# A change to a kernel

A Trainium2 kernel in raw Bass. Each change is traced through the code before it is run; then its result is given, and at the end why.

## The inputs

From the reference program:

~~~python
kernel_name = 'mk_xattn_ffn_d1_seqx_r4_ab06d1'
~~~

The reference program's inputs, by name, type and shape:

~~~text
x: float32 [4, 1024, 256]
ctx_1024: float32 [4, 64, 256]
mask_Bx1xSxS2_ik1: int32 [4, 1, 1024, 64]
L0_xattn_Wq: float32 [256, 256]
L0_xattn_bq: float32 [256]
L0_xattn_Wk: float32 [256, 16]
L0_xattn_bk: float32 [16]
L0_xattn_Wv: float32 [256, 16]
L0_xattn_bv: float32 [16]
L0_xattn_Wo: float32 [256, 256]
L0_xattn_bo: float32 [256]
L0_ffn_mix_kernel: float32 [3, 256]
L0_ffn_W1: float32 [9, 256, 64]
L0_ffn_b1: float32 [9, 64]
L0_ffn_W2: float32 [9, 64, 256]
L0_ffn_b2: float32 [9, 256]
L0_ffn_Wo1: float32 [256, 64]
L0_ffn_bo1: float32 [64]
L0_ffn_Wo2: float32 [64, 9]
L0_ffn_bo2: float32 [9]
L0_ffn_gamma: float32 [256]
L0_ffn_beta: float32 [256]
~~~

## The kernel

This version passes the check below. Parts that the changes do not touch are left out, as marked.

~~~python
from contextlib import ExitStack
import numpy as np
import concourse.bass as bass
from concourse import mybir
F32 = mybir.dt.float32
F32R = mybir.dt.float32r
BF16 = mybir.dt.bfloat16
I32 = mybir.dt.int32
ALU = mybir.AluOpType
ACT = mybir.ActivationFunctionType
AX = mybir.AxisListType
P = 128
B, S, D = 4, 1024, 256
SK = 64
H, DK = 16, 16
NPATH, DM = 9, 64
CH = 512
# ... lines 18 to 46 stand in the diff
        for k in range(NT):
            at = C_BC + P * (m * NT + k)
            c[:, at:at + P] = r == 32 * k + 8 * m + np.arange(P)[None, :] // DK
    c[:, C_VM:C_VM + 32] = r // 64 == np.arange(32)[None, :] // DK
    c[:, C_IO:C_IO + NPATH] = np.arange(NPATH) - NPATH
    return c
def layer_program(nc, x, ctx, mask, Wq, bq, Wk, bk, Wv, bv, Wo, bo, mixk, W1, b1, W2, b2,
                  Wo1, bo1, Wo2, bo2, gamma, beta, consts, out):
    with ExitStack() as stack:
        def sb(name, shape, dt=F32):
            return stack.enter_context(nc.sbuf_tensor(name, shape, dt))
        def sem(name):
# ... lines 59 to 65 stand in the diff
        wo = sb("wo", [P, KD, D])
        wo2 = sb("wo2", [P, NPATH])
        wk = sb("wk", [P, KD, DK])
        wk8 = sb("wk8", [P, KD, P])
        wv = sb("wv", [P, KD, DK])
        bqs = sb("bqs", [P, KD])
        bks = sb("bks", [P, 1])
        bvs = sb("bvs", [P, DK])
        bos, gms, bts = sb("bos", [P, D]), sb("gms", [P, D]), sb("bts", [P, D])
        b1s = sb("b1s", [P, NM])
        bo2s = sb("bo2s", [P, NPATH])
        mks = sb("mks", [P, 3, KD])
# ... lines 78 to 90 stand in the diff
                    sb(f"va{n}", [P, NT]), sb(f"vb{n}", [P, NT]), sb(f"ve{n}", [P, NT]), sb(f"rs{n}", [P, NT]))
# ... lines 92 to 107 stand in the diff
        rD = sb("rD", [P, P])
        osb = sb("osb", [P, KD, CH])
# ... lines 110 to 112 left out
        xm = sb("xm", [P, KD, CH])
        xmh, xml = sb("xmh", [P, KD, S], F32R), sb("xml", [P, KD, S], F32R)
# ... lines 115 to 126 stand in the diff
        gidx = sb("gidx", [P, NT])
        oh = sb("oh", [P, NT, NPATH + 1], BF16)
        x1b = sb("x1b", [P, NT, D])
        xh2f = sb("xh2f", [P, NT, D])
# ... lines 131 to 146 stand in the diff
        s_ln1v, s_ln1r, s_ln1b, s_ln1 = sem("ln1_var"), sem("ln1_rstd"), sem("ln1_bias"), sem("ln1_done")
        s_ln2s, s_ln2h, s_ln2p = sem("ln2_stats"), sem("ln2_halves"), sem("ln2_var_parts")
        s_ln2v, s_ln2r, s_ln2 = sem("ln2_var"), sem("ln2_rstd"), sem("ln2_done")
        s_ln3s, s_ln3h, s_ln3p = sem("ln3_stats"), sem("ln3_halves"), sem("ln3_var_parts")
# ... lines 151 to 162 stand in the diff
        s_wo, s_x1 = sem("wo_in_psum"), sem("x1_done")
        s_x2p, s_x2T = sem("x2T_in_psum"), sem("x2T_copied")
# ... lines 165 to 175 left out
        def at(b, per_row, n):
            return b * per_row + n
# ... lines 178 to 185 stand in the diff
            return vec.rearrange("(o n) -> o n", o=1).broadcast_to([parts, n])
        NFA, NFV, NU = NM, NM + 3, 2 * NM + 3
# ... lines 188 to 196 left out
        class Usual(Path):
            uses = ["h0", "h4", "h1", "gate", "h2", "h3", "rep0", "rep1", "rep2", "rep3", "rep4", "w2a", "w2b"]
            by_act = [u in ("h4", "h0", "h1", "h2", "h3") for u in uses]
            first = 1
# ... lines 201 to 215 left out
        class Last(Path):
            uses = ["h4", "h0", "h1", "gate", "h2", "h3", "rep0", "rep1", "rep2", "rep3", "rep4", "w2a", "w2b"]
            banks = {"h4": 4, "h0": 0, "h1": 1, "h2": 2, "h3": 3, "gate": 5, "rep0": 0, "rep1": 1, "rep2": 2, "rep3": 3,
                     "rep4": 4, "w2a": 5, "w2b": 0}
            first = 0
# ... lines 221 to 223 left out
            def bank(self, j, use):
                return self.banks[use]
            def h(self, m, rows=slice(0, P)):
                return e[rows, m, :]
# ... lines 228 to 236 stand in the diff
        last_y = xin[:, 1]
        def rows_of(m):
            return P if m < 4 else DM + NPATH
        block = stack.enter_context(nc.Block())
        @block.sync
# ... lines 242 to 264 stand in the diff
                sp.dma_start(xin[:, j], xr[:, b + 1, j]).then_inc(s_x[j], 16)
                sp.wait_ge(s_mb, at(b, NJ, j + 1))
                sp.dma_start(min_[:, j], mr[:, b + 1, j]).then_inc(s_m[j], 16)
            def store(b, j):
                sp.wait_ge(s_yo, 1 + at(b, NJ, j + 1))
# ... lines 270 to 286 stand in the diff
                for c in range(KD):
                    load(w1_32[:, c, 0:NPATH * DM].rearrange("p (n m) -> p n m", n=NPATH),
                         W1[:, c * P:(c + 1) * P, :].rearrange("n p m -> p n m"), s_wf)
                load(w1_32[:, :, NPATH * DM:], Wo1.rearrange("(c p) m -> p c m", p=P), s_wf)
                load(w2_32[:, 0:4, :], W2[0:8].rearrange("(t a) m d -> (a m) t d", a=2), s_wf)
# ... lines 292 to 294 left out
                load(b1s[:, 0:4], b1[0:8].rearrange("(t a) m -> (a m) t", a=2), s_wf)
                load(b1s[0:DM, 4:5], b1[8].rearrange("(m o) -> m o", o=1), s_wf)
                load(b1s[DM:, 4:5], bo1.rearrange("(m o) -> m o", o=1), s_wf)
                load(bo2s[:, :], row_broadcast(bo2, NPATH), s_wf)
# ... lines 299 to 311 stand in the diff
            row(B - 1, True, False)
            store(B - 1, 0)
            for half in range(2):
                sp.wait_ge(s_lyo, half + 1)
                h = slice(2 * half, 2 * half + 2)
                sp.dma_start(outr[:, B - 1, 1, h], last_y[:, h, :]).then_inc(s_out[1], 16)
            sp.wait_ge(s_out[0], 16 * B)
            sp.wait_ge(s_out[1], 16 + 16 * (B - 1) + 32)
        @block.tensor
        def _(pe):
# ... lines 322 to 325 left out
            def third_pass(out_, lhs, rhs):
                for k in range(KD):
                    mm = nc.tensor.matmul(out_, lhs(k), rhs(k), start=False, stop=(k == KD - 1))
                return mm
            def context_transposed():
                pe.wait_ge(s_ident, 16)
                pe.wait_ge(s_ctx, 16)
                for b in range(B):
                    for k in range(KD):
                        i = (k * B + b) * SK
                        mm = nc.tensor.transpose(ps[:, 3, i:i + SK], ctx_in[:, b, k * P:(k + 1) * P], ident[0:SK, 0:SK])
                mm.then_inc(s_setup_pe, 1)
            def keys():
                pe.wait_ge(s_setup_v, 2)
                pe.wait_ge(s_wk, 16 * WK_LOADS)
                for k in range(KD):
                    mm = nc.tensor.matmul(ps[:, 4, 0:B * SK].rearrange("p (b s) -> p b s", b=B), wk8[:, k, :],
                                          ctxT[:, k, :, 0, :], start=(k == 0), stop=(k == KD - 1))
                mm.then_inc(s_setup_pe, 1)
            def values():
                for b in range(B):
                    for k in range(KD):
                        mm = nc.tensor.matmul(ps[:, 1, b * DK:(b + 1) * DK], ctxT[:, k, b, :, :], wv[:, k, :],
                                              start=(k == 0), stop=(k == KD - 1))
                mm.then_inc(s_setup_pe, 1)
            def t1(b, j, bank):
# ... lines 352 to 362 stand in the diff
                    for k in range(NT):
                        mm = nc.tensor.transpose(ps[:, bank + c, k * P:(k + 1) * P], xh1[:, k, c * P:(c + 1) * P], ident)
# ... lines 365 to 422 stand in the diff
                    pe.wait_ge(s_e, at(b, NJ * 4, j * 4 + 2 * half + 2))
                    for p in range(4):
                        mm = nc.tensor.matmul(ps[32 * p:32 * p + 32, half, :], vd[:, :], e[:, 4 * half + p, :],
                                              start=True, stop=True)
                mm.then_inc(s_o, 1)
                for p in range(NPAIR):
                    for k in range(NT):
                        mm = nc.tensor.matmul(ps[32 * k:32 * k + 32, 2, 0:P], cst[:, C_E + 32 * p:C_E + 32 * p + 32],
                                              e[:, p, k * P:(k + 1) * P], start=(p == 0), stop=(p == NPAIR - 1))
                mm.then_inc(s_dn, 1)
            def spread(b, j):
                pe.wait_ge(s_rd, at(b, NJ, j + 1))
                for c in range(KD):
                    for k in range(NT):
                        w = C_BC + (c * NT + k) * P
                        mm = nc.tensor.matmul(ps[:, 4 + c, k * P:(k + 1) * P], cst[:, w:w + P], rD[:, :],
                                              start=True, stop=True)
                mm.then_inc(s_bc, 1)
            def project_out(b, j, tiles):
# ... lines 442 to 444 left out
                for k in tiles:
                    for c in range(KD):
                        mm = nc.tensor.matmul(ps[:, k // 2, (k % 2) * D:(k % 2 + 1) * D], osb[:, c, k * P:(k + 1) * P],
                                              wo[:, c, :], start=(c == 0), stop=(c == KD - 1))
                mm.then_inc(s_wo, 1)
            def t2(b, j, front):
# ... lines 451 to 453 left out
                for c in range(KD):
                    for k in range(NT):
                        mm = nc.tensor.transpose(ps[:, c, k * P:(k + 1) * P], xh2[:, j, k, c * P:(c + 1) * P], ident)
# ... lines 457 to 487 left out
            def gate(b, j, L=usual):
                o = take_slot(b, j, "gate", L)
                pe.wait_ge(L.s_fa, L.read_by_act(b, j, L.tanh))
                for k in range(NT):
                    mm = nc.tensor.matmul(o[:, k * NPATH:(k + 1) * NPATH], thT[DM:, k * P:(k + 1) * P],
                                          wo2[DM:, :], start=True, stop=True)
                mm.then_inc(L.s_f, 1)
            def rep(b, j, m, L=usual):
# ... lines 496 to 498 left out
                for k in range(NT):
                    ks = slice(k * P, (k + 1) * P)
                    for a in range(2):
# ... lines 502 to 510 stand in the diff
                if k % 2 == 0 and terms == "hi":
                    take_slot(b, j, ("w2a", "w2b")[k // 2], L)
                o = ps[:, L.bank(j, ("w2a", "w2b")[k // 2]), (k % 2) * D:(k % 2 + 1) * D]
                ks = slice(k * P, (k + 1) * P)
                for m in range(NM):
                    r = rows_of(m)
                    if terms == "hi":
                        if k == 0:
                            pe.wait_ge(L.s_hh, L.count(b, j, NM, m + 1))
                        nc.tensor.matmul(o, L.hi(m, r)[:, ks], w2h[0:r, m, :], start=(m == 0), stop=False)
                        nc.tensor.matmul(o, L.hi(m, r)[:, ks], w2l[0:r, m, :], start=False, stop=False)
                    else:
                        if k == 0:
                            pe.wait_ge(L.s_hl, L.first + L.count(b, j, NM, m + 1))
                        mm = nc.tensor.matmul(o, L.lo(m, r)[:, ks], w2h[0:r, m, :], start=False, stop=(m == NM - 1))
                if k % 2 == 1 and terms == "lo":
                    mm.then_inc(L.s_f, 1)
# ... lines 528 to 531 left out
            def step(n, front, f, after):
# ... lines 533 to 541 stand in the diff
                    w1(*f, 1)
# ... lines 543 to 585 left out
                if after and f:
# ... lines 587 to 597 stand in the diff
            step((0, 0), (0, 1), None, (1, 0))
# ... lines 599 to 629 left out
        def _(act):
            def load(dst, src, s):
                act.dma_start(dst, src).then_inc(s, 16)
# ... lines 633 to 639 left out
            def wq_high():
                act.wait_ge(s_wq, 32)
                nc.scalar.activation(wqh[:, :, :], wq32, ACT.Copy).then_inc(s_wqh, 1)
            def split_ffn_weights():
                act.wait_ge(s_wf, 16 * WF_LOADS)
                nc.scalar.activation(w1h[:, :, :], w1_32, ACT.Copy).then_inc(s_w1h, 1)
# ... lines 646 to 671 stand in the diff
                    act.wait_ge(s_st, at(b, NJ * NPAIR, j * NPAIR + 2 * i + 2))
                    bank = 2 + 2 * (i % 2)
                    nc.scalar.activation(e[:, 2 * i:2 * i + 2, :], ps[:, bank:bank + 2, :], ACT.Exp).then_inc(s_e, 1)
            def pv_copy(b, j):
                act.wait_ge(s_o, at(b, NJ, j + 1))
                act.wait_ge(s_wo, at(b, 2 * NJ, 2 * j))
                nc.scalar.activation(osb[:, :, :], ps[:, 0:2, :], ACT.Copy).then_inc(s_osb, 1)
            def copy_t2(b, j):
                act.wait_ge(s_xm, at(b, NJ * KD, 0))
                for c in range(KD):
                    act.wait_ge(s_x2p, at(b, NJ * KD, j * KD + c + 1))
                    nc.scalar.activation(x2T[:, c, 1 + j * CH:1 + (j + 1) * CH], ps[:, c, :], ACT.Copy).then_inc(s_x2T, 1)
            def layernorm1_apply(b, j):
                act.wait_ge(s_xTp, at(b, NJ * KD, j * KD))
                act.wait_ge(s_ln1b, at(b, NJ, j + 1))
                for k in range(NT):
                    a = nc.scalar.activation(xh1[:, k, :], xin[:, j, k, :], ACT.Identity,
                                             bias=ln1[5][:, k:k + 1], scale=ln1[7][:, k:k + 1])
# ... lines 690 to 698 left out
            def hidden(b, j, m, L=usual):
# ... lines 700 to 709 left out
                else:
                    nc.scalar.activation(L.h(m), ps[:, bank, :], ACT.Identity, bias=b1s[:, m:m + 1]).then_inc(L.s_fa, 1)
            def keep_xh2(b, j):
                act.wait_ge(s_yg, 1 + at(b, NJ, j))
                nc.scalar.activation(xh2f[:, :, :], xh2[:, j], ACT.Copy).then_inc(s_xh2f, 1)
            def selected_hi(b, j, m, L=usual):
                act.wait_ge(L.s_fv, L.read_by_dve(b, j, m + 2))
                r = rows_of(m)
                nc.scalar.activation(L.hi(m, r), L.selected(m, r), ACT.Copy).then_inc(L.s_hh, 1)
            def step(n, front, f, after):
                if n:
                    softmax_exp(*n)
# ... lines 722 to 728 stand in the diff
                if n and not front:
# ... lines 730 to 754 left out
                if n and not front:
                    mixed_hi(n[0], 0, CH - 1)
                if after and f:
                    copies_t1(*after, 0)
            act.wait_ge(s_init, 1)
# ... lines 760 to 766 stand in the diff
            act.wait_ge(s_w1l, 1)
            act.wait_ge(s_w2l, 1)
            act.wait_ge(s_ones, 1)
            with act.Fori(1, B - 1) as r:
# ... lines 771 to 795 left out
        def _(dve):
# ... lines 797 to 801 left out
            def transposed_context_copied():
# ... lines 803 to 805 left out
                ins.then_inc(s_setup_v, 1)
            def key_weights_repeated():
                dve.wait_ge(s_wk, 16 * WK_LOADS)
                v.tensor_copy(wk8[:, :, :].rearrange("p c (h d) -> p c h d", h=8),
                              wk[:, :, :].rearrange("p c (h d) -> p c h d", h=1).broadcast_to([P, KD, 8, DK])).then_inc(s_setup_v, 1)
            def keys():
# ... lines 812 to 835 stand in the diff
            def ffn_weights_lo():
                dve.wait_ge(s_w1h, 1)
                v.tensor_tensor(w1l[:, :, :], w1_32, w1h[:, :, :].bitcast(F32), ALU.subtract).then_inc(s_w1l, 1)
# ... lines 839 to 841 left out
                v.tensor_tensor(w2l[0:r, 4, :], w2_32[0:r, 4, :], w2h[0:r, 4, :].bitcast(F32),
                                ALU.subtract).then_inc(s_w2l, 1)
                dve.wait_ge(s_w2l, 1)
                v.memset(hs[DM:, 4, :], 1.0).then_inc(s_ones, 1)
# ... lines 846 to 864 left out
            def variance(ln, sems, count, stats_count, sign=1.0):
                st, su, dm, mu, va, vb, ve, _ = ln
# ... lines 867 to 885 left out
            def layernorm1_stats(b, j):
# ... lines 887 to 891 left out
                v.tensor_scalar(mb[:, :, :, :], min_[:, j].rearrange("p k (a s) -> p k a s", a=1).broadcast_to([P, NT, 2, SK]),
                                0, MASKED, ALU.is_equal, ALU.mult).then_inc(s_mb, 1)
            def x_lo(b, j, bank):
                dve.wait_ge(s_qp, at(b, NJ * KD, j * KD))
                for c in range(KD):
# ... lines 897 to 922 stand in the diff
            def attn_normalise(b, j):
                dve.wait_ge(s_bc, at(b, NJ, j + 1))
                dve.wait_ge(s_osb, at(b, NJ, j + 1))
                v.tensor_tensor(osb[:, :, :], osb[:, :, :], ps[:, 4:6, :], ALU.mult).then_inc(s_oT, 1)
            def x1_stats(b, j, half):
# ... lines 928 to 931 left out
                v.tensor_tensor(x1[:, j, h, :], ps[:, half, :].rearrange("p (k d) -> p k d", d=D), x1[:, j, h, :],
                                ALU.add).then_inc(s_x1, 1)
# ... lines 934 to 1000 left out
            def residual(b, j, half, L=usual):
# ... lines 1002 to 1008 left out
                v.tensor_tensor(x, x, ps[:, L.bank(j, use), :].rearrange("p (k d) -> p k d", d=D), ALU.add).then_inc(L.s_fv, 1)
# ... lines 1010 to 1018 left out
            def step(n, front, f, after):
# ... lines 1020 to 1027 stand in the diff
                    early_mix(n[0])
                if f:
# ... lines 1030 to 1041 left out
                if f:
# ... lines 1043 to 1049 left out
                    if front:
                        take_max(*front, 2, banks)
                    if n:
# ... lines 1053 to 1068 stand in the diff
                if f:
                    residual(*f, 0)
# ... lines 1071 to 1083 left out
                if n and n[1] == NJ - 1 and front:
                    if not f:
                        dve.wait_ge(s_wf, 16 * WF_LOADS)
                    mix(n[0], 0)
# ... lines 1088 to 1098 stand in the diff
            values()
            step(None, (0, 0), None, (0, 1))
# ... lines 1101 to 1142 left out
            last_finish(B - 1, 1)
        @block.gpsimd
# ... lines 1145 to 1175 stand in the diff
                                cst[:, C_VM:C_VM + 32].rearrange("p (h d) -> p h d", h=2), ALU.mult).then_inc(s_km, 1)
# ... lines 1177 to 1179 left out
            def rstd1(b, j):
# ... lines 1181 to 1183 left out
                g.tensor_tensor(ln1[5][:, :], ln1[3][:, :], ln1[7][:, :], ALU.mult).then_inc(s_ln1b, 1)
# ... lines 1185 to 1212 left out
            def step(n, front, f, after):
# ... lines 1214 to 1230 left out
                if f:
# ... lines 1232 to 1241 stand in the diff
            pool.wait_ge(s_wf, 16 * WF_LOADS)
            step((0, 1), (1, 0), None, (1, 1))
            with pool.Fori(1, B - 1) as r:
# ... lines 1245 to 1250 left out
            g.tensor_tensor(x1[:, 1], x1[:, 1], bts[:, :].rearrange("p (k d) -> p k d", k=1).broadcast_to([P, NT, D]),
                            ALU.add).then_inc(s_lx1b, 1)
# ... lines 1253 to 1273 left out
~~~

## The check

Each version is built for the chip and then run in the instruction-level simulator with its race detector on. The run must end, and the outputs must be finite and agree with the reference within bounds. A version can fail by a data race, a semaphore race, a deadlock, NaN or inf, wrong values, a read of memory that it has not written, or a refusal by the build. The simulator fills memory that was never written with NaN and refuses most reads of bytes that still belong to an earlier tile. The race detector takes semaphore waits and drains, with what follows from them, as order. Queue order serves between TensorE's matmuls and transposes, except in the row-tile case below; on another engine it does not order a compute instruction's write after an earlier compute instruction's read, whatever the distance. It also counts as data races, when nothing orders them, two engines on one PSUM bank and 32-partition quadrant, reads included; two matmuls from different row tiles of one tiling mode into one bank and quadrant; and two Pool instructions in which different Q7 cores both read or both write the same 16 partitions, the cores being counted from each operand's start partition. A wait on an engine's compute instruction covers its earlier compute instructions. Most reads of SBUF or PSUM bytes last written under another tensor's name are refused, padding included.

## Change 1, to the kernel above

~~~diff
--- before.py
+++ after.py
@@ -18,29 +18,37 @@
 NJ = S // CH
 NT = CH // P
 KD = D // P
-NQ = 4
 NPAIR = H // 2
 NM = 5
 EPS = 1e-5
 MASKED = -float(2.0 ** 100)
 C_ID = 0
-C_D4 = C_ID + P
-C_IDK = C_D4 + 4 * SK
-C_SEL = C_IDK + 4 * SK
-C_E = C_SEL + NQ * 4 * SK
+C_IB = C_ID + P
+C_D4 = C_IB + P // 2
+C_D2 = C_D4 + 4 * SK
+C_MI = C_D2 + 2 * SK
+C_SM = C_MI + CH // 2
+C_E = C_SM + 2 * P // 2
 C_BC = C_E + NPAIR * 32
 C_VM = C_BC + KD * NT * P
 C_IO = C_VM + 32
 C_N = C_IO + NPATH
+def as_bf16(ones, word=0x3F80):
+    return np.where(ones, word, 0).astype(np.uint16).view(np.float32)
+def max_column(h):
+    return h % 8 // 4 * 8 + h // 8 * 4 + h % 4
 def constants():
     c = np.zeros((P, C_N), np.float32)
     r = np.arange(P)[:, None]
     hk = np.arange(4 * SK)[None, :]
     c[:, C_ID:C_ID + P] = np.eye(P)
+    c[:, C_IB:C_IB + P // 2] = as_bf16(np.eye(P))
     c[:, C_D4:C_D4 + 4 * SK] = (r % 64) // DK == hk // SK
-    c[:, C_IDK:C_IDK + 4 * SK] = r % 64 == hk % SK
-    for q in range(NQ):
-        c[:, C_SEL + q * 4 * SK:C_SEL + (q + 1) * 4 * SK] = (r % 64 < 32) & (r % 16 == 4 * q + hk // SK)
+    c[:, C_D2:C_D2 + 2 * SK] = (r % 32) // DK == hk[:, :2 * SK] // SK
+    c[:, C_MI:C_MI + CH // 2] = as_bf16(r % SK == np.arange(CH)[None, :] % SK)
+    for t in range(2):
+        head = 8 * t + 2 * (r // 32) + np.arange(2 * SK)[None, :] // SK
+        c[:, C_SM + t * SK:C_SM + (t + 1) * SK] = as_bf16(r % 16 == max_column(head), 0xBF80)
     for p in range(NPAIR):
         c[:, C_E + 32 * p:C_E + 32 * p + 32] = np.arange(32)[None, :] % 16 == 2 * p + r // 64
     for m in range(KD):
@@ -59,7 +67,6 @@
             return stack.enter_context(nc.semaphore(name))
         stack.enter_context(nc.allow_non_contiguous_dma("biases, one value per partition"))
         cst = sb("cst", [P, C_N])
-        ident_b = sb("ident_b", [P, P], BF16)
         wqh, wql = sb("wqh", [P, KD, D], F32R), sb("wql", [P, KD, D], F32R)
         w1h, w1l = sb("w1h", [P, KD, NM * P], F32R), sb("w1l", [P, KD, NM * P], F32R)
         w2h, w2l = sb("w2h", [P, NM, D], F32R), sb("w2l", [P, NM, D], F32R)
@@ -78,13 +85,10 @@
         tables = sb("tables", [P, 4])
         spare = sb("spare", [P, 4])
         halfneg = sb("halfneg", [P, NT])
-        khi = sb("khi", [P, B, SK], F32R)
-        klo = sb("klo", [P, B, SK])
         krep = sb("krep", [P, B, SK])
         vall = sb("vall", [P, B, DK])
-        kmh = sb("kmh", [P, 2, 4 * SK], F32R)
-        kml = sb("kml", [P, 2, 4 * SK], F32R)
-        kms = sb("kms", [P, NQ, 4 * SK], F32R)
+        kmx = sb("kmx", [P, 4 * SK], F32R)
+        kst = sb("kst", [P, 2 * SK])
         vd = sb("vd", [P, 2 * DK])
         def ln_buffers(n):
             return (sb(f"st{n}", [P, NT, 2, 3]), sb(f"su{n}", [P, NT, 3]), sb(f"dm{n}", [P, NT]), sb(f"mu{n}", [P, NT]),
@@ -92,16 +96,17 @@
         xin = sb("xin", [P, NJ, NT, D])
         min_ = sb("min_", [P, NJ, NT, SK], I32)
         mb = sb("mb", [P, NT, 2, SK], BF16)
-        mT = sb("mT", [P, CH])
+        mT = sb("mT", [P, NJ, CH], BF16)
         ln1 = ln_buffers("1")
         ln2 = ln_buffers("2")
         ln3 = ln_buffers("3")
         xh1 = sb("xh1", [P, NT, D])
         xTh, xTl = sb("xTh", [P, KD, CH], F32R), sb("xTl", [P, KD, CH], F32R)
-        qh = sb("qh", [P, NQ, CH], F32R)
-        ql = sb("ql", [P, NQ, CH], F32R)
+        q = sb("q", [P, KD, CH])
+        qr = sb("qr", [P, KD, CH], F32R)
         mx = sb("mx", [P, NT, H])
-        nm = sb("nm", [P, NT, 2 * H], F32R)
+        nm = sb("nm", [P, NT, 4, 2 * H], BF16)
+        nmT = sb("nmT", [P, CH], BF16)
         e = sb("e", [P, NPAIR, CH])
         ctx_in = e[0:SK, 0:2, :].rearrange("p a (b d) -> p (a b) d", d=D)
         ctxT = e[:, 2:4, :].rearrange("p c (b a s) -> p c b a s", b=B, a=2)
@@ -115,12 +120,12 @@
         hs = sb("hs", [P, NM, CH])
         h4s = sb("h4s", [P, CH])
         hmh, hml = sb("hmh", [P, NM, CH], F32R), sb("hml", [P, NM, CH], F32R)
+        lhh, lhl = sb("lhh", [P, NM - 1, CH], F32R), sb("lhl", [P, NM - 1, CH], F32R)
         wq32 = h4s[:, :].rearrange("p (c n) -> p c n", c=KD)
         hs_flat = hs[:, :, :].rearrange("p m t -> p (m t)")
         w1_32 = hs_flat[:, 0:KD * NM * P].rearrange("p (c n) -> p c n", c=KD)
         w2_32 = hs_flat[:, KD * NM * P:KD * NM * P + NM * D].rearrange("p (m n) -> p m n", m=NM)
         thT = sb("thT", [P, CH])
-        nmT = thT[0:32, :]
         gs = sb("gs", [P, NT, NPATH])
         gmax = sb("gmax", [P, NT])
         cand = sb("cand", [P, NT, NPATH])
@@ -131,16 +136,19 @@
         y = sb("y", [P, NT, D])
         ps = stack.enter_context(nc.psum_tensor("ps", [P, 8, CH], F32))
         ident = cst[:, C_ID:C_ID + P]
-        ps_b = ps[:, 2, 0:CH // 2].bitcast(BF16)
+        ident_b = cst[:, C_IB:C_IB + P // 2].bitcast(BF16)
+        mask_ident = cst[:, C_MI:C_MI + CH // 2].bitcast(BF16)
+        max_rows = cst[:, C_SM:C_SM + 2 * SK].bitcast(BF16)
+        def bf16_bank(bank):
+            return ps[:, bank, 0:CH // 2].bitcast(BF16)
         s_ident, s_rows, s_cst = sem("identity_loaded"), sem("score_constants_loaded"), sem("other_constants_loaded")
         s_ctx, s_wk, s_wq = sem("context_loaded"), sem("key_value_weights_loaded"), sem("wq_loaded")
         s_wo_in, s_wf = sem("wo_loaded"), sem("ffn_weights_loaded")
         s_x = [sem(f"x_loaded{j}") for j in range(NJ)]
         s_m = [sem(f"mask_loaded{j}") for j in range(NJ)]
-        s_init, s_kc = sem("memsets_done"), sem("constant_rows_placed")
+        s_init = sem("memsets_done")
         s_wqh, s_wql, s_w1h, s_w1l = sem("wq_hi"), sem("wq_lo"), sem("w1_hi"), sem("w1_lo")
         s_w2h, s_w2l, s_ones = sem("w2_hi"), sem("w2_lo"), sem("b2_selector_ones")
-        s_id = sem("identity_in_bf16")
         s_setup_pe, s_setup_v = sem("setup_products"), sem("setup_copies")
         s_km = sem("score_operands_built")
         s_ln1s, s_ln1h, s_ln1p = sem("ln1_stats"), sem("ln1_halves"), sem("ln1_var_parts")
@@ -151,12 +159,11 @@
         s_ln3v, s_ln3r, s_ln3 = sem("ln3_var"), sem("ln3_rstd"), sem("ln3_done")
         s_mb, s_xb = sem("mask_bias"), sem("x_plus_bo")
         s_mTp, s_mT = sem("maskT_in_psum"), sem("maskT_copied")
-        s_mrow = sem("mask_rows_placed")
         s_xTp, s_xTh, s_xTl = sem("xT_in_psum"), sem("xT_hi"), sem("xT_lo")
-        s_qp, s_qh, s_ql = sem("q_in_psum"), sem("q_hi"), sem("q_lo")
+        s_qp, s_q, s_qr = sem("q_in_psum"), sem("q_copied"), sem("q_rounded")
         s_sn, s_mx = sem("scores_for_max"), sem("max_taken")
         s_nmh, s_nm = sem("negmax_hi"), sem("negmax_split")
-        s_nTp, s_nT, s_nrow = sem("negmaxT_in_psum"), sem("negmaxT_copied"), sem("negmax_rows_placed")
+        s_nTp, s_nT = sem("negmaxT_in_psum"), sem("negmaxT_copied")
         s_st, s_e = sem("scoresT_in_psum"), sem("exp_done")
         s_o, s_dn, s_osb = sem("pv_in_psum"), sem("denominators_in_psum"), sem("pv_copied")
         s_rd, s_bc, s_oT = sem("denominators_inverted"), sem("inverse_spread"), sem("attn_normalised")
@@ -178,8 +185,10 @@
         xr = x.rearrange("b (j k p) d -> p b j k d", p=P, k=NT)
         outr = out.rearrange("b (j k p) d -> p b j k d", p=P, k=NT)
         mr = mask.rearrange("b o (j k p) s -> p (b o) j k s", p=P, k=NT)
-        def halves(par):
-            return (slice(0, 64), slice(64, 128)) if par == 0 else (slice(64, 128), slice(0, 64))
+        def quarter(g):
+            return slice(32 * g, 32 * g + 32)
+        def half_rows(a):
+            return slice(64 * a, 64 * a + 64)
         def banks_for_max(n, f):
             return (6, 2) if n and not f else (2, 4)
         def row_broadcast(vec, n, parts=P):
@@ -228,9 +237,9 @@
             def selected(self, m, r):
                 return e[0:r, m, :] if m < 4 else e[0:r, 5, :]
             def hi(self, m, r):
-                return qh[0:r, m, :] if m < 4 else xTh[0:r, 0, :]
+                return lhh[0:r, m, :] if m < 4 else xTh[0:r, 0, :]
             def lo(self, m, r):
-                return ql[0:r, m, :] if m < 4 else xTl[0:r, 0, :]
+                return lhl[0:r, m, :] if m < 4 else xTl[0:r, 0, :]
             def x(self, k):
                 return xh2[:, 1, k, :]
         usual, last = Usual(s_f, s_fa, s_fv, s_hh, s_hl), Last(s_lf, s_lfa, s_lfv, s_lhh, s_lhl)
@@ -242,23 +251,10 @@
         def _(sp):
             def load(dst, src, s):
                 sp.dma_start(dst, src).then_inc(s, 16)
-            load(ident, consts[:, C_ID:C_ID + P], s_ident)
+            load(cst[:, C_ID:C_D4], consts[:, C_ID:C_D4], s_ident)
             load(xin[:, 0], xr[:, 0, 0], s_x[0])
             load(min_[:, 0], mr[:, 0, 0], s_m[0])
             load(cst[:, C_D4:C_E], consts[:, C_D4:C_E], s_rows)
-            def twice(rows):
-                return rows.rearrange("p (o t) -> p o t", o=1).broadcast_to([rows.shape[0], 2, CH])
-            def place_mask(b, j):
-                sp.wait_ge(s_st, at(b, NJ * NPAIR, j * NPAIR))
-                sp.wait_ge(s_mT, at(b, NJ, j + 1))
-                for par in range(2):
-                    _, mrow = halves(par)
-                    sp.dma_start(qh[mrow, par::2, :].bitcast(F32), twice(mT[mrow, :])).then_inc(s_mrow, 16)
-            def place_maxima(b, j):
-                sp.wait_ge(s_nT, at(b, NJ, j + 1))
-                for par in range(2):
-                    r0 = halves(par)[1].start
-                    sp.dma_start(ql[r0:r0 + 32, par::2, :].bitcast(F32), twice(nmT)).then_inc(s_nrow, 16)
             def next_inputs(b, j):
                 sp.wait_ge(s_ln1, at(b, NJ, j + 1))
                 sp.wait_ge(s_xb, at(b, NJ, j + 1))
@@ -270,17 +266,10 @@
                 sp.dma_start(outr[:, b, j], y[:, :, :]).then_inc(s_out[j], 16)
             def row(r, feed_forward, more):
                 for j in range(NJ):
-                    front = (r, 1) if j == 0 else (r + 1, 0)
-                    if more and not feed_forward:
-                        next_inputs(r, j)
-                    if j == 0 or more:
-                        place_mask(*front)
-                    if more and feed_forward:
+                    if more:
                         next_inputs(r, j)
                     if not feed_forward and j == 0:
                         load_ffn_weights()
-                    if j == 0 or more:
-                        place_maxima(*front)
                     if feed_forward:
                         store(r - 1, j)
             def load_ffn_weights():
@@ -299,13 +288,11 @@
                 load(mks[:, :, :], mixk.rearrange("t (c p) -> p t c", p=P), s_wf)
                 load(gms[:, :], row_broadcast(gamma, D), s_wf)
                 load(bts[:, :], row_broadcast(beta, D), s_wf)
-            place_mask(0, 0)
             load(xin[:, 1], xr[:, 0, 1], s_x[1])
             load(min_[:, 1], mr[:, 0, 1], s_m[1])
             load(cst[:, C_E:], consts[:, C_E:], s_cst)
             load(bos[:, :], row_broadcast(bo, D), s_wo_in)
             load(wo[:, :, :], Wo.rearrange("(c p) n -> p c n", p=P), s_wo_in)
-            place_maxima(0, 0)
             row(0, False, True)
             with sp.Fori(1, B - 1) as r:
                 row(r, True, True)
@@ -352,11 +339,12 @@
                 pe.wait_ge(s_mb, at(b, NJ, j + 1))
                 pe.wait_ge(s_mx, at(b, NJ * NT, j * NT))
                 for k in range(NT):
-                    mm = nc.tensor.transpose(ps_b[:, k * P:(k + 1) * P], mb[:, k, :, :], ident_b[:, :])
+                    mm = nc.tensor.transpose(bf16_bank(2)[:, k * P:(k + 1) * P], mb[:, k, :, :], ident_b)
                 mm.then_inc(s_mTp, 1)
                 pe.wait_ge(s_ln1, at(b, NJ, j + 1))
                 pe.wait_ge(s_nT, at(b, NJ, j))
-                pe.wait_ge(s_ql, at(b, NJ, j))
+                pe.wait_ge(s_q, at(b, NJ * KD, j * KD))
+                pe.wait_ge(s_qr, at(b, NJ, j))
                 for c in range(KD):
                     if bank == 0:
                         pe.wait_ge(s_x2T, at(b, NJ * KD, (j - 2) * KD + c + 1))
@@ -365,58 +353,69 @@
                     mm.then_inc(s_xTp, 1)
             def wq(b, j, bank):
                 pe.wait_ge(s_xTl, at(b, NJ, j + 1))
+                if bank == 0:
+                    pe.wait_ge(s_x2T, at(b, NJ * KD, (j - 1) * KD))
                 for m in range(KD):
                     ms = slice(m * P, (m + 1) * P)
                     two_pass(ps[:, bank + m, :], (lambda k: wqh[:, k, ms], lambda k: wql[:, k, ms]), lambda k: xTh[:, k, :])
                     third_pass(ps[:, bank + m, :], lambda k: wqh[:, k, ms], lambda k: xTl[:, k, :]).then_inc(s_qp, 1)
             def scores_for_max(b, j, k, banks):
                 if k == 0:
-                    pe.wait_ge(s_qh, at(b, NJ, j + 1))
-                    pe.wait_ge(s_mrow, at(b, 32 * NJ, 32 * (j + 1)))
-                    pe.wait_ge(s_km, at(b, 3, 2))
+                    pe.wait_ge(s_qr, at(b, NJ, j + 1))
+                    pe.wait_ge(s_km, at(b, 3, 1))
                     pe.wait_ge(s_mT, at(b, NJ, j + 1))
                 if banks[k % 2] == 2 and k < 2:
                     pe.wait_ge(s_rd, at(b, NJ, j))
                 if banks[k % 2] == 4 and k < 2:
                     pe.wait_ge(s_oT, at(b, NJ, j))
                 if banks[k % 2] == 6 and k < 2:
-                    pe.wait_ge(s_ql, at(b, NJ, j + 1))
+                    pe.wait_ge(s_q, at(b, NJ * KD, (j + 1) * KD))
                 if k >= 2:
                     pe.wait_ge(s_mx, at(b, NJ * NT, j * NT + k - 1))
-                for q in range(NQ):
-                    bank = banks[k % 2] + q // 2
-                    mm = nc.tensor.matmul(ps[:, bank, (q % 2) * 256:(q % 2 + 1) * 256],
-                                          qh[:, q, k * P:(k + 1) * P], kmh[:, q % 2, :],
-                                          start=True, stop=True)
+                ks = slice(k * P, (k + 1) * P)
+                bank = banks[k % 2]
+                for a in range(2):
+                    r = half_rows(a)
+                    nc.tensor.matmul(ps[:, bank + a, :], mT[r, j, ks], mask_ident[r, :], start=True, stop=False)
+                for m in range(KD):
+                    for a in range(2):
+                        r = half_rows(a)
+                        mm = nc.tensor.matmul(ps[:, bank + a, m * 256:(m + 1) * 256], qr[r, m, ks], kmx[r, :],
+                                              start=False, stop=(m == KD - 1))
                 mm.then_inc(s_sn, 1)
             def negmax_transposed(b, j, bank, n):
                 pe.wait_ge(s_nm, at(b, NJ, j + 1))
                 if n:
-                    pe.wait_ge(s_ql, at(b, NJ, j + 1))
+                    pe.wait_ge(s_q, at(b, NJ * KD, (j + 1) * KD))
                 if bank == 0 and n:
                     pe.wait_ge(s_x1, at(b, 2 * NJ, 2 * j))
                 for k in range(NT):
-                    mm = nc.tensor.transpose(ps[0:32, bank, k * P:(k + 1) * P], nm[:, k, :].bitcast(F32), ident)
+                    mm = nc.tensor.transpose(bf16_bank(bank)[:, k * P:(k + 1) * P], nm[:, k, :, :], ident_b)
                 mm.then_inc(s_nTp, 1)
-            def scores_transposed(b, j, front):
-                if front:
-                    pe.wait_ge(s_mT, at(b, NJ, j + 2))
-                pe.wait_ge(s_ql, at(b, NJ, j + 1))
-                pe.wait_ge(s_nrow, at(b, 32 * NJ, 32 * (j + 1)))
-                pe.wait_ge(s_mx, at(b, NJ * NT, (j + 1) * NT))
-                for p in range(NPAIR):
-                    q, c = p // 2, slice((p % 2) * P, (p % 2 + 1) * P)
-                    bank = 2 + p % 4
-                    if p >= 4 and p % 2 == 0:
-                        pe.wait_ge(s_e, at(b, NJ * 4, j * 4 + p // 2 - 1))
-                    nc.tensor.matmul(ps[:, bank, :], kmh[:, q % 2, c], qh[:, q, :], start=True, stop=False)
-                    nc.tensor.matmul(ps[:, bank, :], kml[:, q % 2, c], qh[:, q, :], start=False, stop=False)
-                    nc.tensor.matmul(ps[:, bank, :], kms[:, q, c], ql[:, q, :],
+            def scores_transposed(b, j, t, front):
+                if t == 0:
+                    if front:
+                        pe.wait_ge(s_mT, at(b, NJ, j + 2))
+                    pe.wait_ge(s_q, at(b, NJ * KD, (j + 1) * KD))
+                    pe.wait_ge(s_km, at(b, 3, 2))
+                    pe.wait_ge(s_mx, at(b, NJ * NT, (j + 1) * NT))
+                for g in range(4):
+                    if t and g % 2 == 0:
+                        pe.wait_ge(s_e, at(b, NJ * 4, j * 4 + g // 2 + 1))
+                    nc.tensor.matmul(ps[:, 2 + g, :], kst[quarter(g), :], q[quarter(g), t, :], start=True, stop=False)
+                for g in (0, 2, 1, 3):
+                    r = half_rows(g // 2)
+                    nc.tensor.matmul(ps[:, 2 + g, :], mask_ident[r, 0:P], mT[r, j, :], start=False, stop=False)
+                if t == 0:
+                    pe.wait_ge(s_nT, at(b, NJ, j + 1))
+                for g in range(4):
+                    nc.tensor.matmul(ps[:, 2 + g, :], max_rows[quarter(g), t * P:(t + 1) * P], nmT[quarter(g), :],
                                      start=False, stop=True).then_inc(s_st, 1)
             def pv(b, j, front, f):
                 pe.wait_ge(s_km, at(b, 3, 3))
                 if front and f:
-                    pe.wait_ge(s_ql, at(b, NJ, j + 2))
+                    pe.wait_ge(s_q, at(b, NJ * KD, (j + 2) * KD))
+                    pe.wait_ge(s_qr, at(b, NJ, j + 2))
                 else:
                     pe.wait_ge(s_x2T, at(b, NJ * KD, j * KD))
                 for half in range(2):
@@ -502,9 +501,9 @@
                         p = 2 * m + a
                         if p < NPATH:
                             sel = oh[:, k, p:p + 1].broadcast_to([P, DM])
-                            mm = nc.tensor.matmul(o[a * DM:(a + 1) * DM, ks], sel, ident_b[:, :], start=True, stop=True)
+                            mm = nc.tensor.matmul(o[a * DM:(a + 1) * DM, ks], sel, ident_b, start=True, stop=True)
                         else:
-                            mm = nc.tensor.matmul(o[DM:DM + NPATH, ks], oh[:, k, 0:NPATH], ident_b[:, :],
+                            mm = nc.tensor.matmul(o[DM:DM + NPATH, ks], oh[:, k, 0:NPATH], ident_b,
                                                   start=True, stop=True)
                 mm.then_inc(L.s_f, 1)
             def w2_product(b, j, k, terms, L=usual):
@@ -533,9 +532,11 @@
                 banks = banks_for_max(n, f)
                 fb = 0 if f else 6
                 if n:
-                    scores_transposed(*n, front)
+                    scores_transposed(*n, 0, front)
                 if front:
                     wq(*front, fb)
+                if n:
+                    scores_transposed(*n, 1, front)
                 if f:
                     w1(*f, 0)
                     w1(*f, 4)
@@ -587,11 +588,11 @@
                     t1(*after, 0)
             context_transposed()
             keys()
-            pe.wait_ge(s_id, 1)
             t1(0, 0, 6)
             values()
             pe.wait_ge(s_wqh, 1)
             pe.wait_ge(s_wql, 1)
+            pe.wait_ge(s_rows, 16)
             step(None, (0, 0), None, (0, 1))
             pe.wait_ge(s_cst, 16)
             pe.wait_ge(s_wo_in, 32)
@@ -646,26 +647,24 @@
                 nc.scalar.activation(w2h[:, 0:4, :], w2_32[:, 0:4, :], ACT.Copy)
                 r = DM + NPATH
                 nc.scalar.activation(w2h[0:r, 4, :], w2_32[0:r, 4, :], ACT.Copy).then_inc(s_w2h, 1)
-            def copies_t1(b, j, bank):
+            def copies_t1(b, j, bank, first=False):
                 act.wait_ge(s_mTp, at(b, NJ, j + 1))
-                act.wait_ge(s_mrow, at(b, 32 * NJ, 32 * j))
-                nc.scalar.activation(mT[:, :], ps_b, ACT.Copy).then_inc(s_mT, 1)
+                if not first:
+                    act.wait_ge(s_st, at(b, NJ * NPAIR, (j - 1) * NPAIR))
+                nc.scalar.activation(mT[:, j, :], bf16_bank(2), ACT.Copy).then_inc(s_mT, 1)
                 act.wait_ge(s_qp, at(b, NJ * KD, j * KD))
                 for c in range(KD):
                     act.wait_ge(s_xTp, at(b, NJ * KD, j * KD + c + 1))
                     nc.scalar.activation(xTh[:, c, :], ps[:, bank + c, :], ACT.Copy).then_inc(s_xTh, 1)
-            def q_hi(b, j, bank):
+            def q_copy(b, j, bank):
                 act.wait_ge(s_st, at(b, NJ * NPAIR, j * NPAIR))
                 for m in range(KD):
                     act.wait_ge(s_qp, at(b, NJ * KD, j * KD + m + 1))
-                    for par in range(2):
-                        r, _ = halves(par)
-                        a = nc.scalar.activation(qh[r, 2 * m + par, :], ps[r, bank + m, :], ACT.Identity, bias=bqs[r, m:m + 1])
-                a.then_inc(s_qh, 1)
+                    nc.scalar.activation(q[:, m, :], ps[:, bank + m, :], ACT.Identity, bias=bqs[:, m:m + 1]).then_inc(s_q, 1)
             def maxima(b, j, bank):
                 act.wait_ge(s_nTp, at(b, NJ, j + 1))
-                act.wait_ge(s_nrow, at(b, 32 * NJ, 32 * j))
-                nc.scalar.activation(nmT, ps[0:32, bank, :], ACT.Copy).then_inc(s_nT, 1)
+                act.wait_ge(s_st, at(b, NJ * NPAIR, j * NPAIR))
+                nc.scalar.activation(nmT[:, :], bf16_bank(bank), ACT.Copy).then_inc(s_nT, 1)
             def softmax_exp(b, j):
                 act.wait_ge(s_dn, at(b, NJ, j))
                 for i in range(4):
@@ -722,7 +721,7 @@
                 if f and f[1] == 0:
                     mixed_hi(*f)
                 if front:
-                    q_hi(*front, 0 if f else 6)
+                    q_copy(*front, 0 if f else 6)
                 if f:
                     hidden(*f, 0)
                     hidden(*f, 4)
@@ -760,7 +759,7 @@
             nc.scalar.activation(tables[:, :], halfneg[:, :], ACT.Exp)
             wq_high()
             layernorm1_apply(0, 0)
-            copies_t1(0, 0, 6)
+            copies_t1(0, 0, 6, True)
             step(None, (0, 0), None, (0, 1))
             step((0, 0), (0, 1), None, (1, 0))
             step((0, 1), (1, 0), None, (1, 1))
@@ -812,24 +811,11 @@
                 dve.wait_ge(s_setup_pe, 2)
                 v.tensor_scalar(krep[:, :, :], ps[:, 4, 0:B * SK].rearrange("p (b s) -> p b s", b=B), bks[:, 0:1],
                                 float(DK) ** -0.5, ALU.add, ALU.mult).then_inc(s_setup_v, 1)
-                dve.wait_ge(s_setup_v, 3)
-                v.tensor_copy(khi[:, :, :], krep[:, :, :]).then_inc(s_setup_v, 1)
-                dve.wait_ge(s_setup_v, 4)
-                v.tensor_tensor(klo[:, :, :], krep[:, :, :], khi[:, :, :].bitcast(F32), ALU.subtract).then_inc(s_setup_v, 1)
             def values():
                 dve.wait_ge(s_setup_pe, 3)
                 v.tensor_tensor(vall[:, :, :], ps[:, 1, 0:B * DK].rearrange("p (b d) -> p b d", b=B),
                                 bvs[:, :].rearrange("p (b d) -> p b d", b=1).broadcast_to([P, B, DK]),
                                 ALU.add).then_inc(s_setup_v, 1)
-            def constant_rows():
-                dve.wait_ge(s_rows, 16)
-                for q in range(NQ):
-                    _, m = halves(q % 2)
-                    v.tensor_copy(kms[m, q, :], cst[m, C_SEL + q * 256:C_SEL + (q + 1) * 256])
-                for par in range(2):
-                    _, m = halves(par)
-                    a = v.tensor_copy(kmh[m, par, :], cst[m, C_IDK:C_IDK + 256])
-                a.then_inc(s_kc, 1)
             def wq_lo():
                 dve.wait_ge(s_wqh, 1)
                 v.tensor_tensor(wql[:, :, :], wq32, wqh[:, :, :].bitcast(F32), ALU.subtract).then_inc(s_wql, 1)
@@ -897,26 +883,23 @@
                     dve.wait_ge(s_xTh, at(b, NJ * KD, j * KD + c + 1))
                     a = v.tensor_tensor(xTl[:, c, :], ps[:, bank + c, :], xTh[:, c, :].bitcast(F32), ALU.subtract)
                 a.then_inc(s_xTl, 1)
-            def q_lo(b, j, bank):
-                dve.wait_ge(s_qh, at(b, NJ, j + 1))
+            def q_round(b, j):
                 for m in range(KD):
-                    for par in range(2):
-                        r, _ = halves(par)
-                        a = v.scalar_tensor_tensor(out=ql[r, 2 * m + par, :], in0=ps[r, bank + m, :], scalar=bqs[r, m:m + 1],
-                                                   in1=qh[r, 2 * m + par, :].bitcast(F32), op0=ALU.add, op1=ALU.subtract)
-                a.then_inc(s_ql, 1)
+                    dve.wait_ge(s_q, at(b, NJ * KD, j * KD + m + 1))
+                    a = v.tensor_copy(qr[:, m, :], q[:, m, :])
+                a.then_inc(s_qr, 1)
             def take_max(b, j, k, banks):
                 dve.wait_ge(s_sn, at(b, NJ * NT, j * NT + k + 1))
                 bank = banks[k % 2]
                 v.tensor_reduce(mx[:, k, :].rearrange("p (a h) -> p a h", a=2),
                                 ps[:, bank:bank + 2, :].rearrange("p a (h s) -> p a h s", s=SK),
                                 AX.X, ALU.max).then_inc(s_mx, 1)
-            def negate_max(b, j):
+            def split_max(b, j):
                 dve.wait_ge(s_mx, at(b, NJ * NT, (j + 1) * NT))
-                v.tensor_scalar(nm[:, :, 0:H], mx[:, :, :], -1.0, None, ALU.mult).then_inc(s_nmh, 1)
+                maxima = mx[:, :, :].rearrange("p k (r h) -> p k r h", r=1).broadcast_to([P, NT, 4, H])
+                v.tensor_copy(nm[:, :, :, 0:H], maxima).then_inc(s_nmh, 1)
                 dve.wait_ge(s_nmh, at(b, NJ, j + 1))
-                v.scalar_tensor_tensor(out=nm[:, :, H:2 * H], in0=mx[:, :, :], scalar=-1.0,
-                                       in1=nm[:, :, 0:H].bitcast(F32), op0=ALU.mult, op1=ALU.subtract).then_inc(s_nm, 1)
+                v.tensor_tensor(nm[:, :, :, H:2 * H], maxima, nm[:, :, :, 0:H], ALU.subtract).then_inc(s_nm, 1)
             def invert(b, j):
                 dve.wait_ge(s_dn, at(b, NJ, j + 1))
                 v.reciprocal(rD[:, :], ps[:, 2, 0:P]).then_inc(s_rd, 1)
@@ -1020,8 +1003,8 @@
                 banks = banks_for_max(n, f)
                 if after and not f:
                     layernorm1_stats(*after)
-                if front and n:
-                    q_lo(*front, 0 if f else 6)
+                if front:
+                    q_round(*front)
                 if f and f[1] == 0:
                     mix(f[0], 1)
                 if n and not front:
@@ -1053,16 +1036,14 @@
                         x1_stats(*n, 0)
                     if front:
                         take_max(*front, 3, banks)
-                        negate_max(*front)
+                        split_max(*front)
                 else:
                     if front:
                         take_max(*front, 2, banks)
                         take_max(*front, 3, banks)
-                        negate_max(*front)
+                        split_max(*front)
                     if n:
                         x1_stats(*n, 0)
-                if front and not n:
-                    q_lo(*front, 6)
                 if n:
                     x1_stats(*n, 1)
                     layernorm2_apply(*n, f)
@@ -1088,11 +1069,8 @@
                     mixed_lo(n[0], 0)
             transposed_context_copied()
             layernorm1_stats(0, 0)
-            dve.wait_ge(s_ident, 16)
-            v.tensor_copy(ident_b[:, :], ident).then_inc(s_id, 1)
             memsets()
             key_weights_repeated()
-            constant_rows()
             keys()
             wq_lo()
             x_lo(0, 0, 6)
@@ -1145,31 +1123,18 @@
         def _(pool):
             g = nc.gpsimd
             g.memset(halfneg[:, :], -0.5).then_inc(s_init, 1)
-            g.memset(kml[:, :, :].bitcast(F32), 0.0)
-            g.memset(ql[:, :, :].bitcast(F32), 0.0).then_inc(s_init, 1)
             g.memset(spare[:, 0:1], 0.0).then_inc(s_yg, 1)
             g.memset(spare[:, 1:2], 0.0).then_inc(s_yo, 1)
             g.memset(spare[:, 2:3], 0.0).then_inc(s_out[1], 16)
             g.memset(spare[:, 3:4], 0.0).then_inc(s_hl, 1)
             def operands(b):
                 pool.wait_ge(s_st, at(b, NJ * NPAIR, 0))
-                def keys(src, rows):
-                    k = src[rows, bass.ds(b, 1), :]
-                    return k.broadcast_to([64, 4, SK])
-                def d4(rows):
-                    return cst[rows, C_D4:C_D4 + 256].rearrange("p (h s) -> p h s", h=4)
-                def to(dst, rows, i):
-                    return dst[rows, i, :].rearrange("p (h s) -> p h s", h=4)
-                for par in range(2):
-                    r, _ = halves(par)
-                    g.tensor_tensor(to(kmh, r, par), keys(khi[:, :, :].bitcast(F32), r), d4(r), ALU.mult)
-                    g.tensor_tensor(to(kml, r, par), keys(klo, r), d4(r), ALU.mult)
-                    for q in (par, par + 2):
-                        a = g.tensor_tensor(to(kms, r, q), keys(khi[:, :, :].bitcast(F32), r), d4(r), ALU.mult)
-                    a.then_inc(s_km, 1)
-                    pool.wait_ge(s_km, at(b, 3, par + 1))
+                g.tensor_tensor(kmx[:, :].rearrange("p (h s) -> p h s", h=4), krep[:, bass.ds(b, 1), :].broadcast_to([P, 4, SK]),
+                                cst[:, C_D4:C_D4 + 4 * SK].rearrange("p (h s) -> p h s", h=4), ALU.mult).then_inc(s_km, 1)
+                g.tensor_tensor(kst[:, :].rearrange("p (h s) -> p h s", h=2), krep[:, bass.ds(b, 1), :].broadcast_to([P, 2, SK]),
+                                cst[:, C_D2:C_D2 + 2 * SK].rearrange("p (h s) -> p h s", h=2), ALU.mult).then_inc(s_km, 1)
             def value_operand(b):
-                pool.wait_ge(s_setup_v, 6)
+                pool.wait_ge(s_setup_v, 4)
                 pool.wait_ge(s_cst, 16)
                 pool.wait_ge(s_dn, at(b, NJ, 0))
                 g.tensor_tensor(vd[:, :].rearrange("p (h d) -> p h d", h=2), vall[:, bass.ds(b, 1), :].broadcast_to([P, 2, DK]),
@@ -1232,10 +1197,10 @@
                     rstd(ln3, s_ln3v, s_ln3r, at(f[0], NJ, f[1] + 1))
                 if f:
                     finish(*f)
-            pool.wait_ge(s_init, 2)
+            pool.wait_ge(s_init, 1)
             rstd1(0, 0)
-            pool.wait_ge(s_setup_v, 5)
-            pool.wait_ge(s_kc, 1)
+            pool.wait_ge(s_setup_v, 3)
+            pool.wait_ge(s_rows, 16)
             step(None, (0, 0), None, (0, 1))
             pool.wait_ge(s_wo_in, 32)
             step((0, 0), (0, 1), None, (1, 0))
~~~

### Trace

1. Hunks in order.
 - Constants: `C_IDK`, `C_SEL` go; `C_IB`, `C_D2`, `C_MI`, `C_SM` come, partly bf16 packed in fp32 words.
 - Buffers: `ident_b`, `khi`, `klo`, `kmh`, `kml`, `kms`, `qh`, `ql` go; `kmx`, `kst`, `q`, `qr`, `nmT`, `lhh`, `lhl` come; `mT` becomes `[P, NJ, CH]` bf16; `nm` becomes bf16 with four copies.
 - Semaphores: `s_kc`, `s_id`, `s_mrow`, `s_nrow` go; `s_qh`/`s_ql` become `s_q` (2 per item) and `s_qr` (1 per item).
 - SP: row-placing DMAs go. PE: `t1`, `wq`, `scores_for_max`, `negmax_transposed`, `scores_transposed` (split by t), `pv`. ACT: `copies_t1`, `q_copy`, `maxima`. DVE: `q_round`, `split_max`. Pool: `operands`, fewer memsets, new counts.

2. Constant layout. `C_IB` takes 64 words, `C_D4` 256, `C_D2` 128, `C_MI` 256, `C_SM` 128. `as_bf16(np.eye(P))` is 128 uint16, viewed as 64 floats. The `C_MI` block is 512 uint16 in 256 floats. Each t of `C_SM` is 128 uint16 in `SK` = 64 floats, and `max_rows` spans 2*SK words, so `t * P` in bf16 units lands on block t. All widths agree.

3. Head indexing. q tile m, row p is head 8m + p//16. `scores_for_max` half a, columns `m * 256`, gives column a*8 + m*4 + hh in `mx`, with head 8m + 4a + hh. `max_column(h)` = `h % 8 // 4 * 8 + h // 8 * 4 + h % 4` inverts this: head 13 is m=1, a=1, hh=1, column 13; the formula gives 8+4+1 = 13. Head 6 gives 8+0+2 = 10, and a=1, hh=2 gives 10. In `scores_transposed`, quarter g of tile t holds heads 8t+2g and the next, matching `head` in `C_SM` and the `(r % 32) // DK` of `C_D2`. The exp pair index is 4t+g, heads 2p and 2p+1, as `C_E` expects.

4. Maximum and sign. `nm` holds +max as bf16 hi in columns 0:16 and the remainder in 16:32, four times, so after transposition each quarter has hi and lo rows; `r % 16` selects both, times -1 (0xBF80). The rounding residue is a common shift per row and head, and cancels in the normalisation. MASKED is -2^100, exact in bf16. A fully masked row gives -2^100 after the mask product, then 0 after the maximum, in the printed order. Is the rougher `qr` x `kmx` maximum harmful? It shifts only the exponent; the exp input uses fp32 `q` and `kst`.

5. Row tiles. `scores_for_max` puts a=0 in `bank` and a=1 in `bank + 1`, so the two 64-row tiles never share a bank. In `scores_transposed`, bank 2+g receives tile g of 32 rows, then `half_rows(g // 2)` of 64 rows, then tile g again. Within one tiling mode each bank sees one row tile: 32-row banks 2,3,4,5 from tiles 0,1,2,3; 64-row banks 2,3 from half 0, banks 4,5 from half 1. But bank 3 gets half 1 in `scores_for_max` and half 0 here; between them stands `pe.wait_ge(s_mx, at(b, NJ * NT, (j + 1) * NT))`. In the other direction bank 4 (half 1, then half 0) is separated by the `s_oT` wait, and bank 3 by `s_rd`. The setup transposes of `ctx_in` use half 0 in bank 3; the first a=1 write there follows `s_km`, which follows `s_setup_v` 3, after the DVE copy.

6. Written bits. Both score groups open with `start=True` over all 512 columns, then add. In `scores_for_max` only the m=1 product has `stop=True`, covering columns 256:512; the Trainium skill's page "PSUM — Partial Sum Buffer" says `last_mm` has no observable effect. No value hinges on it.

7. exp pacing. t=0 raises `s_st` by 4; exp i=0 needs 2, i=1 needs 4. t=1, g=0 waits for `s_e` 4j+1, which frees banks 2,3; g=2 waits for 4j+2, which frees 4,5. exp i=2 needs 6 and i=3 needs 8. The increments come from different row tiles; the Trainium skill's page "TensorE: Matmul & The Clock Gate" has matmuls completing in program order, so the counts mean what they say.

8. `wq` now stands between t=0 and t=1, ahead of the `s_e` waits. What did these cover? The ACT reads of `x2T` in banks 0,1. The new `pe.wait_ge(s_x2T, at(b, NJ * KD, (j - 1) * KD))` covers items through i-2, the last `t2`. The xT reads are covered by `s_xTl`, and the negmax read by `s_nT` in t=0. Item i's `x_lo` belongs to the preceding step, so no cycle appears.

9. Reuse of `mT`. Item i takes slot j, last used by i-2. `copies_t1` waits for `s_st` 16b+8(j-1) = 8(i-1), which means i-2 is complete, and its `scores_for_max` is earlier on PE. For i=1 the wait is 0; i=0 passes `True`. That step has n = i-2, whose products PE issues first: no deadlock.

10. Reuse of `q`, `qr`, `nmT`, `nm`. `q_copy` and `maxima` wait for `s_st` 8i. `q_round` waits on `s_q`, hence on the previous item's `s_st`, hence on its `scores_for_max` reads of `qr`. `split_max` waits on the new item's `s_mx`, behind the old negmax transposes. `scores_transposed` reads `q` after `s_q` 2(i+1) and `nmT` after `s_nT`.

11. Pool. Old par halves had waits between differing start partitions; both new products use 128 partitions, same cores. `kmx` and `kst` for row b wait for `s_st` 16b, covering both reads. `s_km` counts 1, 2, 3 agree with the waits. `s_setup_v` is now context 1, wk8 2, krep 3, values 4, matching waits 3 and 4. `s_init` has one printed increment, and the wait is 1.

12. Constant loads. The first load covers `C_ID:C_D4`, `ident_b` included, before `s_ident` 16. `mask_ident` and `max_rows` lie in `C_D4:C_E`; PE waits for `s_rows` 16 before its first step, Pool too.

13. PSUM for q. DVE no longer reads it, so `s_q` alone guards banks fb and fb+1 in `negmax_transposed`, `pv` and the bank-6 case. The negmax transposes now write 128 partitions instead of 32. For bank 0 the `s_x1` wait 2i covers all partitions; the calling lines are left out.

14. Operands and space. `split_max` has three free dims, NT, 4, 16. Bf16 transposes write bf16 PSUM with even, unit-step runs, and `kst` with `q` are both fp32. Bytes removed (about 31.5 KiB with `cst` and the old `nm`) exceed those added (about 29.5 KiB). `Last.hi`/`lo` move to `lhh`/`lhl`, fp32r with the same shapes.

15. First step order. DVE `q_round(0,0)` waits on `s_q`; its chain needs `x_lo(0,0)` and `wq_lo`, both issued earlier, and PE `values()`, before the step. No cycle.

16. Weighing. No fault follows from the printed lines. The riskiest new access is `wq` into banks 0,1 before the exp waits, closed by the added `s_x2T` wait; next come the mixed row tiles in banks 2 to 5, closed by the `s_mx`, `s_rd` and `s_oT` waits. What remains open is the hidden call sites. The forecast is a pass.

Verdict before the run: it passes the check (chance of passing: 73 in 100).

### Result

The version passed the check. It also gave the right result on a Trainium2 chip.

## Why change 1 passed

A near version failed with a data race:

~~~text
PsumBankConflict: PSUM bank conflict (core 0): Activation READ(ps) and the earlier DVE READ(ps) both use PSUM bank 6, partitions 0-31, and nothing orders them: the earlier instruction is DVE instruction #34 and engine Activation is only synchronized with DVE instructions through #21.
Prior Instruction I-2990 : DVE TensorScalarPtr wait:S[q_in_psum]>=1 out=[dt.float32r@qr_set:[[1024, 128], [1, 512]]] in=[dt.float32@ps_set+3072:[[4096, 128], [1, 512]], dt.float32@bqs_set:[[2, 128], [1, 1]]] op0=AluOpType.add reverse0=False op1=AluOpType.bypass reverse1=False apply_transpose=False is_tensor_scalar_addr=False is_scalar_tensor_tensor=False is_tensor_tensor_scan=False negate_second_output=False 
[cut]
~~~

From that version to this one (the hunks that bear on the fault; 6 others are left out):

~~~diff
--- before.py
+++ after.py
@@ -659,6 +661,5 @@
                 for m in range(KD):
                     act.wait_ge(s_qp, at(b, NJ * KD, j * KD + m + 1))
-                    a = nc.scalar.activation(q[:, m, :], ps[:, bank + m, :], ACT.Identity, bias=bqs[:, m:m + 1])
-                a.then_inc(s_q, 1)
+                    nc.scalar.activation(q[:, m, :], ps[:, bank + m, :], ACT.Identity, bias=bqs[:, m:m + 1]).then_inc(s_q, 1)
             def maxima(b, j, bank):
                 act.wait_ge(s_nTp, at(b, NJ, j + 1))
@@ -883,8 +884,8 @@
                     a = v.tensor_tensor(xTl[:, c, :], ps[:, bank + c, :], xTh[:, c, :].bitcast(F32), ALU.subtract)
                 a.then_inc(s_xTl, 1)
-            def q_round(b, j, bank):
+            def q_round(b, j):
                 for m in range(KD):
-                    dve.wait_ge(s_qp, at(b, NJ * KD, j * KD + m + 1))
-                    a = v.tensor_scalar(qr[:, m, :], ps[:, bank + m, :], bqs[:, m:m + 1], None, ALU.add)
+                    dve.wait_ge(s_q, at(b, NJ * KD, j * KD + m + 1))
+                    a = v.tensor_copy(qr[:, m, :], q[:, m, :])
                 a.then_inc(s_qr, 1)
             def take_max(b, j, k, banks):
@@ -1004,5 +1005,5 @@
                     layernorm1_stats(*after)
                 if front:
-                    q_round(*front, 0 if f else 6)
+                    q_round(*front)
                 if f and f[1] == 0:
                     mix(f[0], 1)
~~~

The place most easily broken is the consumption of q from PSUM. Both ACT and DVE need it, and `wq` signals both at once through `s_qp`. In this version only ACT reads the banks: `nc.scalar.activation(q[:, m, :], ps[:, bank + m, :], ...).then_inc(s_q, 1)`. DVE's `q_round` waits for `s_q` at `j * KD + m + 1` and copies `q[:, m, :]` from SBUF.

In the near version `q_round` waited on `s_qp` and read `ps[:, bank + m, :]` itself. The message prints that instruction: `wait:S[q_in_psum]>=1`, output `qr_set`, input `ps_set+3072`. 3072 is 6 × 512 words, so bank 6 and m = 0. The ACT read is not printed; it is likely `q_copy`, released by the same count. The deciding rule is that two engines reading one bank and quadrant unordered conflict, reads included. The check, the message and the Trainium skill's page "PSUM — Partial Sum Buffer" agree on it.

The kernel before the change also had both engines read the bank, but `q_lo` first waited on `s_qh`, raised after ACT's last q read. With the DVE read gone, `s_q` alone can guard reuse of banks fb and fb+1, and its waits count KD per item.

The trace in hindsight. The forecast was right. Step 13 decided it: "DVE no longer reads it, so `s_q` alone guards banks fb and fb+1". Step 10 adds that `q_round` waits on `s_q`. Step 16 ranked `wq` and the mixed row tiles as riskiest, while the near version broke at the q reads. The recount gives 31.5 KiB removed (`cst` taken net) and 29.5 KiB added, and head 13 falls in column 13. Steps 13 and 16 left hidden call sites open; the pass closes them for the simulator, and the chip run gave the right result.

To carry over. When a second engine's use of a matmul result is rewritten, check that its PSUM read, where both engines read one bank and quadrant, is either ordered against the first engine's read or replaced by a read of the SBUF copy behind that copy's semaphore. Waiting for the matmul alone orders neither reader against the other.
